# A change to a kernel

A Trainium2 kernel in raw Bass. Each change is traced through the code before it is run; then its result is given, and at the end why.

## The inputs

From the reference program:

~~~python
kernel_name = 'mk_adaln_ffn_d1_seqx_r2_e0f863'
~~~

The reference program's inputs, by name, type and shape:

~~~text
x: float32 [16, 512, 512]
itok_B_0_2: int32 [16]
L0_cond_W1: float32 [512, 128]
L0_cond_b1: float32 [128]
L0_cond_v: float32 [128]
L0_ffn_ln_gamma: float32 [512]
L0_ffn_ln_beta: float32 [512]
L0_ffn_fc1_q: int32 [512, 2048]
L0_ffn_fc1_scales: float32 [4, 2048]
L0_ffn_fc1_bias: float32 [2048]
L0_ffn_fc2_q: int32 [2048, 512]
L0_ffn_fc2_scales: float32 [16, 512]
L0_ffn_fc2_bias: float32 [512]
~~~

## The kernel

This version passes the check below. Parts that the changes do not touch are left out, as marked.

~~~python
from contextlib import ExitStack
import concourse.bass as bass
from concourse import mybir
ALU = mybir.AluOpType
ACT = mybir.ActivationFunctionType
AX_X = mybir.AxisListType.X
F32 = mybir.dt.float32
F32R = mybir.dt.float32r
I32 = mybir.dt.int32
P = 128
NEG = -1e30
EPS = 1e-5
def build(nc, x, itok, cond_w, cond_b, cond_v, gamma, beta, fc1_q, fc1_s, fc1_b, fc2_q, fc2_s, fc2_b, out):
    B, S, D = x.shape
    F = fc1_q.shape[1]
# ... lines 16 to 34 stand in the diff
        w2_lo = sb("w2_lo", [P, NF, D], F32R)
        wc_hi = sb("wc_hi", [P, ND, P], F32R)
        wc_lo = sb("wc_lo", [P, ND, P], F32R)
        hT_hi = sb("hT_hi", [P, ND, S], F32R)
        hT_lo = sb("hT_lo", [P, ND, S], F32R)
        xt = [sb(f"x{p}", [P, NJ, D]) for p in range(2)]
        scratch = sb("scratch", [P, NJ * SLOT])
        xs_hi = sb("xs_hi", [P, D], F32R)
        xs_lo = sb("xs_lo", [P, D], F32R)
        part_hi = sb("part_hi", [P, S], F32R)
        part_lo = sb("part_lo", [P, S], F32R)
        coef_hi = sb("coef_hi", [P, S], F32R)
# ... lines 47 to 65 stand in the diff
        bet = sb("bet", [P, ND])
        b1 = sb("b1", [P, NF])
        b1x = sb("b1x", [P, NF])
        tok_i = sb("tok_i", [P, B], I32)
        tok = sb("tok", [P, B])
        is0 = sb("is0", [P, B])
        is1 = sb("is1", [P, B])
        row_i = sb("row_i", [P, NJ], I32)
        row_f = sb("row_f", [P, NJ])
        row_a = sb("row_a", [P, NJ])
        row_b = sb("row_b", [P, NJ])
        par = sb("par", [P, B, 8])
        cur = sb("cur", [P, 8])
# ... lines 79 to 91 left out
        dcnt = small()
# ... lines 93 to 99 left out
        rstd = [small() for _ in range(2)]
        th = scratch[:, 0:S]
# ... lines 102 to 106 left out
        pooled = [scratch[:, J * SLOT:J * SLOT + D] for J in range(NJ)]
        wc_f = scratch[:, SLOT:SLOT + ND * P]
        def by_block(ap):
            return ap.rearrange("p (j n) -> p j n", j=NJ)
        def f32(ap):
            return ap.bitcast(F32)
        def bank(name):
            return ctx.enter_context(nc.psum_tensor(name, [P, 512], F32))
        z_ps = [bank(f"z_ps{r}") for r in range(NJ)]
        y_ps = [bank(f"y_ps{i}") for i in range(2)]
        a_ps = [bank(f"a_ps{i}") for i in range(2)]
        const_in = sem("const_in")
        bias_in = sem("bias_in")
        x_in = [sem(f"x_in{J}") for J in range(NJ)]
        stored = [sem(f"stored{J}") for J in range(NJ)]
        pool_const = sem("pool_const")
        pool_step = sem("pool_step")
# ... lines 124 to 133 stand in the diff
        b1_ready = sem("b1_ready")
        xt_tr = sem("xt_tr")
        xt_hi = sem("xt_hi")
        xt_ready = sem("xt_ready")
        at_done = sem("at_done")
        tanh_done = sem("tanh_done")
        sc_mm = sem("sc_mm")
        sc_ready = sem("sc_ready")
        args_ready = sem("args_ready")
        exp_done = sem("exp_done")
# ... lines 144 to 146 left out
        xs_used = sem("xs_used")
        usum_done = sem("usum_done")
        usum_ready = sem("usum_ready")
# ... lines 150 to 165 left out
        fc2_done = sem("fc2_done")
        final_done = sem("final_done")
        LAST = 2 * NF - 4
        PE_PLAN = {3: [("T", 0)], 4: [("AT", 0), ("T", 1)], 5: [("AT", 1), ("T", 2)], 6: [("AT", 2), ("T", 3)],
                   7: [("AT", 3)], 8: [("SC", 0)], 13: [("U", 0)], 14: [("U", 1), ("USUM", 0)], 15: [("U", 2)],
                   16: [("U", 3), ("DSUM", 0)], 17: [("PZ", 0)], 18: [("PZ", 1)], 19: [("PZ", 2)], 20: [("PZ", 3)]}
        ACT_PLAN = {3: [("XT", 0)], 4: [("XT", 1)], 5: [("XT", 2)], 6: [("XT", 3)], 7: [("TANH", 0)],
                    8: [("SC", 0)], 12: [("EXP", 0)], 16: [("U", 0)], 17: [("PZ", 0)], 18: [("PZ", 1)],
                    19: [("PZ", 2)], 20: [("PZ", 3)]}
        DVE_PLAN = {3: [("XT", 0)], 4: [("XT", 1)], 5: [("XT", 2)], 6: [("XT", 3)], 7: [("PAR", 0)],
# ... lines 176 to 184 stand in the diff
            x_dram = x.rearrange("b (j p) d -> (b j) p d", p=P)
            out_dram = out.rearrange("b (j p) d -> (b j) p d", p=P)
            def load_x(a, p):
                for J in range(NJ):
                    sp.dma_start(xt[p][:, J, :], x_dram[bass.ds(a * NJ + J, 1), :, :].rearrange("a p d -> p (a d)")).then_inc(x_in[J], 16)
            def store(b, p, J):
                sp.wait_ge(final_done, b * NJ + (J + 1))
                sp.dma_start(out_dram[bass.ds(b * NJ + J, 1), :, :].rearrange("a p d -> p (a d)"), xt[p][:, J, :]).then_inc(stored[J], 16)
            load_x(0, 0)
            sp.dma_start(wc_f.rearrange("p (c a) -> p c a", c=ND), cond_w.rearrange("(c p) a -> p c a", p=P)).then_inc(const_in, 16)
            sp.dma_start(b1c[:], cond_b.rearrange("(p o) -> p o", o=1)).then_inc(const_in, 16)
            sp.dma_start(v_col[:], cond_v.rearrange("(p o) -> p o", o=1)).then_inc(const_in, 16)
# ... lines 197 to 224 stand in the diff
                    store(b - 1, p, J)
                for J in range(NJ):
                    sp.wait_ge(stored[J], b * 16)
                    sp.dma_start(xt[p][:, J, :], x_dram[bass.ds((b + 1) * NJ + J, 1), :, :].rearrange("a p d -> p (a d)")).then_inc(x_in[J], 16)
            with sp.Fori(0, B // 2 - 1) as i:
                turn(i * 2 + 1, 0)
                turn(i * 2 + 2, 1)
            for b in (B - 2, B - 1):
                for J in range(NJ):
                    store(b, b % 2, J)
            for J in range(NJ):
                sp.wait_ge(stored[J], 16 * B)
        @block.gpsimd
        def _(pool):
            done = [0]
            def link(ins):
                done[0] += 1
                ins.then_inc(pool_const, 1)
                pool.wait_ge(pool_const, done[0])
            link(nc.gpsimd.memset(ident[:], 0.0))
            link(nc.gpsimd.affine_select(out=ident[:], in_=ident[:], compare_op=ALU.not_equal, fill=1.0, base=0,
                                         pattern=[[-1, P]], channel_multiplier=1))
            link(nc.gpsimd.memset(sgn[:], 0.0))
            link(nc.gpsimd.affine_select(out=sgn[:], in_=sgn[:], compare_op=ALU.is_ge, fill=1.0, base=0,
                                         pattern=[[-1, P]], channel_multiplier=1))
            link(nc.gpsimd.affine_select(out=sgn[:], in_=sgn[:], compare_op=ALU.is_ge, fill=-1.0, base=0,
                                         pattern=[[1, P]], channel_multiplier=-1))
            link(nc.gpsimd.memset(sgn_blk[:], 0.0))
            link(nc.gpsimd.memset(pen_sel[:], 0.0))
            link(nc.gpsimd.memset(pen_own[:], 0.0))
            for q in range(4):
                rows = slice(32 * q, 32 * q + 32)
                link(nc.gpsimd.affine_select(out=sgn_blk[rows, :], in_=sgn_blk[rows, :], compare_op=ALU.is_ge,
                                             fill=1.0, base=0, pattern=[[-1, NJ]], channel_multiplier=1))
                link(nc.gpsimd.affine_select(out=sgn_blk[rows, :], in_=sgn_blk[rows, :], compare_op=ALU.is_ge,
                                             fill=-1.0, base=0, pattern=[[1, NJ]], channel_multiplier=-1))
                link(nc.gpsimd.affine_select(out=pen_sel[rows, :], in_=pen_sel[rows, :], compare_op=ALU.is_equal,
                                             fill=NEG, base=0, pattern=[[1, NJ]], channel_multiplier=-1))
                link(nc.gpsimd.affine_select(out=pen_own[rows, :], in_=pen_own[rows, :], compare_op=ALU.not_equal,
                                             fill=NEG, base=0, pattern=[[1, NJ]], channel_multiplier=-1))
            link(nc.gpsimd.iota(row_i[:], pattern=[[P, NJ]], base=0, channel_multiplier=1))
            link(nc.gpsimd.memset(one_col, 1.0))
            assert done[0] == POOL_CONSTS
            def split_x(a, p, n):
# ... lines 269 to 275 stand in the diff
                nc.gpsimd.tensor_tensor(xs_lo[:], xt[p][:, J, :], f32(xs_hi[:]), ALU.subtract).then_inc(xs_ready, 1)
            def add_bias(a, p, J):
                pool.wait_ge(res_added, a * NJ + (J + 1))
                nc.gpsimd.tensor_tensor(xt[p][:, J, :], xt[p][:, J, :], b2h[:], ALU.add).then_inc(bias_added, 1)
            def stage_a(a, p, first=False):
                for n in range(8):
                    split_x(a, p, n)
                if first:
                    pool.wait_ge(bias_in, 16)
                    link(nc.gpsimd.tensor_scalar(b2h[:], b2h[:], 0.5, None, ALU.mult))
# ... lines 286 to 288 left out
            with pool.Fori(0, B // 2 - 1) as i:
                stage_a(i * 2 + 1, 1)
                stage_a(i * 2 + 2, 0)
            stage_a(B - 1, 1)
        @block.scalar
        def _(act):
            def copy(o, i):
                return nc.scalar.activation(o, i, ACT.Copy)
            def xt_hi_part(a, s):
                act.wait_ge(xt_tr, a * NJ + (s + 1))
                if s:
                    act.wait_ge(at_done, a * NJ + s)
                copy(part_hi[:], a_ps[0][:]).then_inc(xt_hi, 1)
            def tanh(a, _):
                act.wait_ge(at_done, a * NJ + NJ)
                nc.scalar.activation(th, a_ps[1][:], ACT.Tanh, bias=b1c[:, 0:1]).then_inc(tanh_done, 1)
            def scores(a, _):
                act.wait_ge(sc_mm, a + 1)
                copy(sc_row, a_ps[0][:]).then_inc(sc_ready, 1)
            def exps(a, _):
# ... lines 309 to 314 left out
            def u_hi_part(a, _):
                act.wait_ge(xs_used, a * 8 + NJ)
                copy(u_rows[:], a_ps[0][:]).then_inc(u_hi, 1)
            def pool_rows(a, J):
# ... lines 319 to 321 left out
                nc.scalar.activation(pooled[J], a_ps[J % 2][:], ACT.Copy, scale=c_row[:, J:J + 1]).then_inc(pooled_done, 1)
            def h_hi_part(a, c):
                if c == 0 and not (isinstance(a, int) and a == 0):
                    act.wait_ge(fc1_done, a * NF)
                act.wait_ge(h_tr, a * ND + (c + 1))
                copy(hT_hi[:, c, :], a_ps[c % 2][:]).then_inc(hT_hi_done, 1)
            steps = {"XT": xt_hi_part, "TANH": tanh, "SC": scores, "EXP": exps, "U": u_hi_part, "PZ": pool_rows}
            def silu(b, k):
                act.wait_ge(fc1_done, b * NF + (k + 1))
                if k >= 2 or not (isinstance(b, int) and b == 0):
                    act.wait_ge(split_done, b * NF + (k - 1))
                nc.scalar.activation(y_f[k % 2][:], y_ps[k % 2][:], ACT.Silu, bias=b1[:, k:k + 1]).then_inc(silu_done, 1)
            def ffn(b, with_a, first=False):
                for k in range(2):
                    if first:
                        silu(b, k)
                    else:
                        act.wait_ge(fc1_done, b * NF + (k + 1))
                        act.wait_ge(split_done, b * NF + (k - 1))
                        nc.scalar.activation(y_f[k % 2][:], y_ps[k % 2][:], ACT.Silu,
                                             bias=b1[:, k:k + 1]).then_inc(silu_done, 1)
                for h in range(LAST):
                    if h % 2 == 0:
                        silu(b, h // 2 + 2)
                    if with_a:
                        for name, n in ACT_PLAN.get(h, []):
                            steps[name](b + 1, n)
# ... lines 349 to 370 stand in the diff
            with act.Fori(1, B // 2 - 1) as i:
                ffn(i * 2, True)
                ffn(i * 2 + 1, True)
            ffn(B - 2, True)
            ffn(B - 1, False)
        @block.vector
        def _(dve):
            v = nc.vector
            done = [0]
            def link(ins):
                done[0] += 1
# ... lines 382 to 388 stand in the diff
            link(v.tensor_copy(wc_flat[0], wc_f))
            link(v.tensor_tensor(wc_flat[1], wc_f, f32(wc_flat[0]), ALU.subtract))
            link(v.tensor_copy(tok[:], tok_i[:]))
            link(v.tensor_scalar(is0[:], tok[:], 0.0, None, ALU.is_equal))
            link(v.tensor_scalar(is1[:], tok[:], 1.0, None, ALU.is_equal))
            link(v.tensor_tensor(par[:, :, 0], is1[:], is0[:], ALU.subtract))
            link(v.tensor_scalar(par[:, :, 1], tok[:], 0.0, NEG, ALU.not_equal, ALU.mult))
            link(v.tensor_scalar(par[:, :, 2], tok[:], 1.0, NEG, ALU.not_equal, ALU.mult))
            link(v.tensor_scalar(par[:, :, 3], par[:, :, 0], 0.0, NEG, ALU.not_equal, ALU.mult))
            dve.wait_ge(pool_const, POOL_CONSTS)
            link(v.tensor_copy(row_f[:], row_i[:]))
            link(v.tensor_scalar(row_a[:], row_f[:], float(S - 2), None, ALU.subtract))
            link(v.tensor_scalar(row_b[:], row_f[:], -1.0, 1.0, ALU.mult, ALU.add))
            for J in range(NJ):
                cnt = par[:, :, 4 + J]
                link(v.tensor_scalar(cnt, is0[:], row_a[:, J:J + 1], float(S - 1), ALU.mult, ALU.add))
                link(v.scalar_tensor_tensor(cnt, is1[:], row_b[:, J:J + 1], cnt, ALU.mult, ALU.add))
            v.tensor_copy(b1[:], b1x[:]).then_inc(consts_ready, 1)
            class Chain:
                def __init__(self, a):
                    self.base, self.n = a * A_STEPS, 0
# ... lines 410 to 413 left out
            def xt_lo_part(a, s, p, ch):
                dve.wait_ge(xt_hi, a * NJ + (s + 1))
                v.tensor_tensor(part_lo[:], a_ps[0][:], f32(part_hi[:]), ALU.subtract).then_inc(xt_ready, 1)
            def params(a, _, p, ch):
                flat = par[:].rearrange("p b k -> p (b k)")
                ch(v.tensor_copy(cur[:], flat[:, bass.ds(a * 8, 8)]))
                ch(v.tensor_scalar(pen_p[:], sgn[:], cur[:, 0:1], NEG, ALU.is_equal, ALU.mult))
                ch(v.tensor_scalar(pen_c[:], sgn_blk[:], cur[:, 0:1], NEG, ALU.is_equal, ALU.mult))
                ch(v.tensor_tensor(pen_c[:], pen_c[:], pen_own[:], ALU.min))
            def scans(a, _, p, ch):
# ... lines 424 to 428 left out
            def columns(a, _, p, ch):
                ch(v.tensor_reduce(blk_max[:], by_block(sc_row), AX_X, ALU.max))
                ch(v.tensor_tensor(by_block(th), by_block(sc_row), ident[:].rearrange("p (o n) -> p o n", o=1).to_broadcast([P, NJ, P]), ALU.mult))
                ch(v.tensor_reduce(s_col[:], by_block(th), AX_X, ALU.add))
                ch(v.tensor_tensor(e_arg[:], s_col[:], blk_max[:], ALU.subtract))
                ch(v.tensor_tensor(m_sel[:], blk_max[:], pen_sel[:], ALU.add))
                ch(v.tensor_reduce(m_col[:], m_sel[:], AX_X, ALU.max))
            def row_max(a, _, p, ch):
                ch(v.tensor_tensor(th, fwd[:, 0:S], bwd[:, 1:S + 1], ALU.max))
                ch(v.tensor_scalar(sc_row, fwd[:, 1:S + 1], cur[:, 1:2], None, ALU.add))
                ch(v.scalar_tensor_tensor(sc_row, bwd[:, 0:S], cur[:, 2:3], sc_row, ALU.add, ALU.max))
                ch(v.scalar_tensor_tensor(sc_row, th, cur[:, 3:4], sc_row, ALU.add, ALU.max))
            def exp_args(a, _, p, ch):
                ch(v.tensor_tensor(by_block(p_f), pen_p[:].rearrange("p (o n) -> p o n", o=1).to_broadcast([P, NJ, P]), by_block(sc_row), ALU.subtract))
                v.tensor_tensor(by_block(c_f), pen_c[:].rearrange("p (n o) -> p n o", o=1).to_broadcast([P, NJ, P]), by_block(sc_row),
                                ALU.subtract).then_inc(args_ready, 1)
            def split_e(a, _, p, ch):
                dve.wait_ge(exp_done, a * 6 + 1)
                flat = e_cols[:].rearrange("p l m -> p (l m)")
                def diag(q):
                    return flat[:, 32 * q:32 * q + (NJ - 1) * (P + 1) + 1:P + 1]
                ch(v.tensor_copy(diag(0), e_f[:]))
                ch(v.tensor_copy(diag(2), e_f[:]))
                ch(v.tensor_tensor(diag(1), e_f[:], f32(diag(0)), ALU.subtract))
                v.tensor_tensor(diag(3), e_f[:], f32(diag(0)), ALU.subtract).then_inc(e_ready, 1)
            def split_pc(a, _, p, ch):
                dve.wait_ge(exp_done, a * 6 + 6)
                ch(v.tensor_copy(part_hi[:], p_f))
                ch(v.tensor_tensor(part_lo[:], p_f, f32(part_hi[:]), ALU.subtract))
                ch(v.tensor_copy(coef_hi[:], c_f))
# ... lines 459 to 469 stand in the diff
                v.tensor_tensor(u_rows[64:, :], a_ps[0][64:, :], f32(u_rows[64:, :]), ALU.subtract).then_inc(u_ready, 1)
            def row_stats(a, J, p, ch):
                dve.wait_ge(pooled_done, a * NJ + (J + 1))
                ch(v.bn_stats(stats[:, J, :], pooled[J]))
                dve.wait_ge(xs_ready, a * 8 + (NJ + J + 1))
                v.tensor_tensor(xt[p][:, J, :], xt[p][:, J, :], pooled[J], ALU.add).then_inc(res_added, 1)
                ch(v.bn_aggr(mv[:, J, :], stats[:, J, :]))
            def row_rstd(a, _, p, ch):
                ch(v.tensor_scalar(ve[:], mv[:, :, 1], EPS, None, ALU.add))
                ch(v.tensor_scalar(rs_i[:].bitcast(I32), ve[:].bitcast(I32), 1, None, ALU.logical_shift_right))
                ch(v.tensor_scalar(rstd[0][:].bitcast(I32), rs_i[:].bitcast(I32), -1.0, float(0x5f3759df), ALU.mult, ALU.add))
                for n in range(3):
                    y, new = rstd[n % 2], rstd[(n + 1) % 2]
                    ch(v.tensor_tensor(nt[:], y[:], y[:], ALU.mult))
                    ch(v.scalar_tensor_tensor(nt[:], nt[:], -0.5, ve[:], ALU.mult, ALU.mult))
                    ch(v.scalar_tensor_tensor(new[:], nt[:], 1.5, y[:], ALU.add, ALU.mult))
            def normalise(a, _, p, ch):
                dve.wait_ge(res_added, a * NJ + NJ)
                for J in range(NJ):
                    v.tensor_scalar(pooled[J], pooled[J], mv[:, J, 0:1], rstd[1][:, J:J + 1], ALU.subtract,
                                    ALU.mult).then_inc(h_ready, 1)
            def h_lo_part(a, c):
                dve.wait_ge(hT_hi_done, a * ND + (c + 1))
                v.tensor_tensor(hT_lo[:, c, :], a_ps[c % 2][:], f32(hT_hi[:, c, :]), ALU.subtract).then_inc(hT_done, 1)
            steps = {"XT": xt_lo_part, "PAR": params, "SCAN": scans, "COLS": columns, "ROWMAX": row_max,
                     "ARGS": exp_args, "E": split_e, "PC": split_pc, "USUM": split_usum, "DSUM": row_scale,
                     "U": split_u, "LN": row_stats, "RSTD": row_rstd, "H": normalise}
            def split_y(b, k):
                dve.wait_ge(silu_done, b * NF + (k + 1))
                if k >= 2 or not (isinstance(b, int) and b == 0):
                    dve.wait_ge(fc2_done, b * NF + (k - 1))
                v.tensor_copy(y_hi[k % 2][:], y_f[k % 2][:]).then_inc(yhi_done, 1)
                dve.wait_ge(yhi_done, b * NF + (k + 1))
                v.tensor_tensor(y_lo[k % 2][:], y_f[k % 2][:], f32(y_hi[k % 2][:]), ALU.subtract).then_inc(split_done, 1)
            def finish(b, p):
                dve.wait_ge(fc2_done, b * NF + NF)
                for r in range(NJ):
                    dve.wait_ge(bias_added, b * NJ + (r + 1))
                    v.tensor_tensor(xt[p][:, r, :], z_ps[r][:], xt[p][:, r, :], ALU.add).then_inc(final_done, 1)
            def ffn(b, p, with_a):
                ch = Chain(b + 1)
                split_y(b, 0)
                for h in range(2 * NF - 3):
                    if h % 2 == 0:
                        split_y(b, h // 2 + 1)
                    if with_a:
                        for name, n in DVE_PLAN.get(h, []):
                            steps[name](b + 1, n, 1 - p, ch)
                if with_a:
                    assert ch.n == A_STEPS, ch.n
# ... lines 520 to 551 stand in the diff
                ffn(i * 2, 0, True)
                ffn(i * 2 + 1, 1, True)
            ffn(B - 2, 0, True)
            ffn(B - 1, 1, False)
        @block.tensor
# ... lines 557 to 581 stand in the diff
            def u_sum(a, L, p):
                if L == 0:
                    pe.wait_ge(e_ready, a + 1)
                pe.wait_ge(xs_ready, a * 8 + (L + 1))
                mm(a_ps[0][:], e_cols[:, L, :], xs_hi[:], start=(L == 0), stop=False)
# ... lines 587 to 603 stand in the diff
                if J == 0:
                    pe.wait_ge(u_ready, a + 1)
                elif J == 1:
                    pe.wait_ge(c_ready, a + 1)
                else:
                    pe.wait_ge(pooled_done, a * NJ + (J - 1))
                pe.wait_ge(xs_ready, a * 8 + (NJ + J + 1))
                mm(o, part_hi[:, cols], xs_hi[:], start=True, stop=False)
                mm(o, part_hi[:, cols], xs_lo[:], start=False, stop=False)
                mm(o, part_lo[:, cols], xs_hi[:], start=False, stop=False).then_inc(xs_used, 1)
                mm(o, coef_hi[:, cols], u_rows[:], start=False, stop=False)
                mm(o, coef_lo[:, cols], u_rows[:], start=False, stop=True).then_inc(pz_done, 1)
            def transpose_h(a, c):
                if c == 0:
                    pe.wait_ge(h_ready, a * NJ + NJ)
                if c >= 2:
                    pe.wait_ge(hT_done, a * ND + (c - 1))
                for J in range(NJ):
                    last = nc.tensor.transpose(a_ps[c % 2][:, J * P:(J + 1) * P], pooled[J][:, c * P:(c + 1) * P], ident[:])
                last.then_inc(h_tr, 1)
            steps = {"T": transpose_x, "AT": project, "SC": scores, "U": u_sum, "USUM": e_sums, "DSUM": p_sums,
                     "PZ": pool_block}
            def fc1(b, k):
                if k < 2:
                    pe.wait_ge(hT_done, b * ND + ND)
                if k >= 2 or not (isinstance(b, int) and b == 0):
                    pe.wait_ge(silu_done, b * NF + (k - 1))
                o, cols = y_ps[k % 2][:], slice(k * P, (k + 1) * P)
                for c in range(ND):
                    mm(o, w1_hi[:, c, cols], hT_hi[:, c, :], start=(c == 0), stop=False)
                    mm(o, w1_hi[:, c, cols], hT_lo[:, c, :], start=False, stop=False)
# ... lines 635 to 642 stand in the diff
                    mm(z_ps[r][:], y_hi[k % 2][:, rows], w2_hi[:, k, :], start=(k == 0), stop=False)
                    mm(z_ps[r][:], y_hi[k % 2][:, rows], w2_lo[:, k, :], start=False, stop=False)
                    last = mm(z_ps[r][:], y_lo[k % 2][:, rows], w2_hi[:, k, :], start=False, stop=(k == NF - 1))
                last.then_inc(fc2_done, 1)
            def ffn(b, p, with_a):
                for h in range(LAST):
                    if h % 2 == 0:
                        fc1(b, h // 2 + 2)
                    else:
                        fc2(b, h // 2)
                    if with_a:
                        for name, n in PE_PLAN.get(h, []):
                            steps[name](b + 1, n, 1 - p)
                if with_a:
                    transpose_h(b + 1, 0)
                    transpose_h(b + 1, 1)
                fc2(b, NF - 2)
                if with_a:
                    transpose_h(b + 1, 2)
                    transpose_h(b + 1, 3)
                fc2(b, NF - 1)
                if with_a:
                    fc1(b + 1, 0)
# ... lines 666 to 683 stand in the diff
            ffn(0, 0, True)
            ffn(1, 1, True)
            with pe.Fori(1, B // 2 - 1) as i:
                ffn(i * 2, 0, True)
                ffn(i * 2 + 1, 1, True)
            ffn(B - 2, 0, True)
            ffn(B - 1, 1, False)
_INS = ['x', 'itok_B_0_2', 'L0_cond_W1', 'L0_cond_b1', 'L0_cond_v', 'L0_ffn_ln_gamma', 'L0_ffn_ln_beta',
        'L0_ffn_fc1_q', 'L0_ffn_fc1_scales', 'L0_ffn_fc1_bias', 'L0_ffn_fc2_q', 'L0_ffn_fc2_scales',
        'L0_ffn_fc2_bias']
def kernel(**inputs):
# ... lines 695 to 700 left out
    for name in _INS:
        a = _np.ascontiguousarray(inputs[name])
        arrays[f"in_{name}_dram"] = a
        args.append(nc.dram_tensor(f"in_{name}_dram", a.shape, _mybir.dt.from_np(a.dtype), kind="ExternalInput").ap())
    shape = arrays["in_x_dram"].shape
    args.append(nc.dram_tensor("out_0_dram", shape, _mybir.dt.float32, kind="ExternalOutput").ap())
# ... lines 707 to 709 left out
~~~

## The check

Each version is built for the chip and then run in the instruction-level simulator with its race detector on. The run must end, and the outputs must be finite and agree with the reference within bounds. A version can fail by a data race, a semaphore race, a deadlock, NaN or inf, wrong values, a read of memory that it has not written, or a refusal by the build. The simulator fills memory that was never written with NaN and refuses most reads of bytes that still belong to an earlier tile.

## Change 1, to the kernel above

~~~diff
--- before.py
+++ after.py
@@ -16,19 +16,21 @@
     NJ = S // P
     ND = D // P
     NF = F // P
-    UNIT = 512
-    NQ = F // UNIT
+    NG = NF // ND
     assert cond_w.shape == [D, P] or tuple(cond_w.shape) == (D, P)
     assert S == 512 and D == 512 and NJ == 4 and ND == 4 and NF == 16 and B % 2 == 0
-    NPREP = ND * NQ + NF
     SLOT = 514
     POOL_CONSTS = 26
-    A_STEPS = 47
+    A_STEPS = 49
     with ExitStack() as ctx:
         def sb(name, shape, dt=F32):
             return ctx.enter_context(nc.sbuf_tensor(name, shape, dt))
         def sem(name):
             return ctx.enter_context(nc.semaphore(name))
+        with ExitStack() as raw:
+            q1, s1, q2, s2 = (raw.enter_context(nc.sbuf_tensor(name, shape, dt)) for name, shape, dt in (
+                ("fc1_codes", [P, ND, F], I32), ("fc1_scaled", [P, ND, F], F32),
+                ("fc2_codes", [P, NF, D], I32), ("fc2_scaled", [P, NF, D], F32)))
         w1_hi = sb("w1_hi", [P, ND, F], F32R)
         w1_lo = sb("w1_lo", [P, ND, F], F32R)
         w2_hi = sb("w2_hi", [P, NF, D], F32R)
@@ -47,19 +49,18 @@
         coef_lo = sb("coef_lo", [P, S], F32R)
         e_cols = sb("e_cols", [P, NJ, P], F32R)
         u_rows = sb("u_rows", [P, D], F32R)
-        u_sums = sb("u_sums", [P, 2], F32R)
+        u_sums = sb("u_sums", [P, P], F32R)
         y_f = [sb(f"y_f{i}", [P, S]) for i in range(2)]
         y_hi = [sb(f"y_hi{i}", [P, S], F32R) for i in range(2)]
         y_lo = [sb(f"y_lo{i}", [P, S], F32R) for i in range(2)]
         b2h = sb("b2h", [P, D])
-        stage_s = [y_f[0], y_f[1], b2h, sb("stage_s3", [P, UNIT])]
         ident = sb("ident", [P, P])
         v_bc = sb("v_bc", [P, P])
         sgn = sb("sgn", [P, P])
         sgn_blk = sb("sgn_blk", [P, NJ])
         pen_sel = sb("pen_sel", [P, NJ])
         pen_own = sb("pen_own", [P, NJ])
-        ones2 = sb("ones2", [P, 2], F32R)
+        ones = sb("ones", [P, P], F32R)
         b1c = sb("b1c", [P, 1])
         v_col = sb("v_col", [P, 1])
         gam = sb("gam", [P, ND])
@@ -124,10 +125,8 @@
         dve_const = sem("dve_const")
         dve_step = sem("dve_step")
         consts_ready = sem("consts_ready")
-        q_in = [sem(f"q_in{j}") for j in range(4)]
-        s_in = [sem(f"s_in{j}") for j in range(4)]
+        w_in = [sem(f"w_in{g}") for g in range(2 * ND)]
         wf_ready = sem("wf_ready")
-        wg_ready = sem("wg_ready")
         whi_ready = sem("whi_ready")
         w_ready = sem("w_ready")
         beta_done = sem("beta_done")
@@ -176,9 +175,18 @@
                     8: [("SCAN", 0)], 9: [("COLS", 0)], 10: [("ROWMAX", 0)], 11: [("ARGS", 0)], 12: [("E", 0)],
                     13: [("PC", 0)], 14: [("USUM", 0)], 16: [("DSUM", 0), ("U", 0)], 17: [("LN", 0)],
                     18: [("LN", 1)], 19: [("LN", 2)], 20: [("LN", 3)], 21: [("RSTD", 0)], 22: [("H", 0)]}
-        def in_order(plan):
-            return [step for h in sorted(plan) for step in plan[h]]
-        stage_q = [xt[1][:, j, :] for j in range(4)]
+        def in_order(plan, units=()):
+            out = list(dict(units).get("first", []))
+            for h in sorted(plan):
+                for step in plan[h]:
+                    out += [step] + list(dict(units).get(step, []))
+            return out
+        DVE_UNITS = {("XT", 3): [("D", 0)], ("ARGS", 0): [("D", 1), ("D", 2)], ("PC", 0): [("L", 0), ("D", 3)],
+                     ("DSUM", 0): [("L", 1)], ("U", 0): [("L", 2)], ("LN", 0): [("D", 4)], ("LN", 1): [("L", 3)],
+                     ("LN", 2): [("D", 5)], ("H", 0): [("L", 4), ("D", 6), ("L", 5), ("D", 7), ("L", 6), ("L", 7)]}
+        ACT_UNITS = {("SC", 0): [("H", 0)], ("EXP", 0): [("H", 1), ("H", 2)], ("U", 0): [("H", 3)],
+                     ("PZ", 2): [("H", 4)], ("PZ", 3): [("H", 5)]}
+        PE_UNITS = {("SC", 0): [("B", 0), ("B", 1), ("B", 2)], ("U", 3): [("B", 3)]}
         block = ctx.enter_context(nc.Block())
         @block.sync
         def _(sp):
@@ -197,28 +205,15 @@
             sp.dma_start(gam[:], gamma.rearrange("(c p) -> p c", p=P), allow_slow_non_contiguous=True).then_inc(const_in, 16)
             sp.dma_start(bet[:], beta.rearrange("(c p) -> p c", p=P), allow_slow_non_contiguous=True).then_inc(const_in, 16)
             sp.dma_start(b1x[:], fc1_b.rearrange("(c p) -> p c", p=P), allow_slow_non_contiguous=True).then_inc(const_in, 16)
+            sp.dma_start(b2h[:], fc2_b.rearrange("(o d) -> o d", o=1).to_broadcast([P, D])).then_inc(bias_in, 16)
             sp.dma_start(tok_i[:], itok.rearrange("(o d) -> o d", o=1).to_broadcast([P, B])).then_inc(const_in, 16)
-            def load_unit(i, j, q_src, s_src, wait):
-                if wait is not None:
-                    sp.wait_ge(w_ready, i * 4 + (j - 3))
-                    sp.wait_ge(beta_done, wait)
-                sp.dma_start(stage_q[j].bitcast(I32), q_src).then_inc(q_in[j], 16)
-                sp.dma_start(stage_s[j][:], s_src.to_broadcast([P, UNIT])).then_inc(s_in[j], 16)
-            def load_w1(i, wait):
-                for j in range(NQ):
-                    load_unit(i, j, fc1_q[bass.ds(i * P, P), j * UNIT:(j + 1) * UNIT],
-                              fc1_s[bass.ds(i, 1), j * UNIT:(j + 1) * UNIT], i * 4 + (j - 3) if wait else None)
-            def load_w2(i):
-                for j in range(4):
-                    load_unit(i + ND, j, fc2_q[bass.ds((i * 4 + j) * P, P), :],
-                              fc2_s[bass.ds(i * 4 + j, 1), :], ND * NQ)
-            load_w1(0, False)
-            with sp.Fori(1, ND) as i:
-                load_w1(i, True)
-            with sp.Fori(0, NF // 4) as i:
-                load_w2(i)
-            sp.wait_ge(w_ready, NPREP)
-            sp.dma_start(b2h[:], fc2_b.rearrange("(o d) -> o d", o=1).to_broadcast([P, D])).then_inc(bias_in, 16)
+            for c in range(ND):
+                sp.dma_start(q1[:, c, :], fc1_q[c * P:(c + 1) * P, :]).then_inc(w_in[c], 16)
+                sp.dma_start(s1[:, c, :], fc1_s[c:c + 1, :].to_broadcast([P, F])).then_inc(w_in[c], 16)
+            for g in range(ND):
+                rows = slice(g * NG, (g + 1) * NG)
+                sp.dma_start(q2[:, rows, :], fc2_q[g * NG * P:(g + 1) * NG * P, :].rearrange("(k p) d -> p k d", p=P)).then_inc(w_in[ND + g], 16)
+                sp.dma_start(s2[:, rows, :], fc2_s[rows, :].rearrange("(o k) d -> o k d", o=1).to_broadcast([P, NG, D])).then_inc(w_in[ND + g], 16)
             load_x(1, 1)
             def turn(b, p):
                 for J in range(NJ):
@@ -269,7 +264,8 @@
                 J = n % NJ
                 if n < NJ:
                     pool.wait_ge(x_in[J], a * 16 + 16)
-                pool.wait_ge(xs_used, a * 8 + n)
+                if n or not isinstance(a, int) or a:
+                    pool.wait_ge(xs_used, a * 8 + n)
                 nc.gpsimd.tensor_tensor(xs_hi[:], xt[p][:, J, :], one_col[:, 0:1].to_broadcast([P, D]),
                                         ALU.mult).then_inc(pool_step, 1)
                 pool.wait_ge(pool_step, a * 8 + (n + 1))
@@ -349,22 +345,23 @@
                 if with_a:
                     for c in range(ND):
                         h_hi_part(b + 1, c)
-            def split_w(i, j, dst):
-                act.wait_ge(wg_ready, i * 4 + (j + 1))
-                copy(dst, stage_s[j][:]).then_inc(whi_ready, 1)
-            w1_flat = w1_hi[:].rearrange("p c f -> p (c f)")
-            w2_flat = w2_hi[:].rearrange("p c f -> p (c f)")
+            def w_hi_part(g, _):
+                act.wait_ge(wf_ready, g + 1)
+                if g < ND:
+                    nc.scalar.activation(w1_hi[:, g, :], s1[:, g, :], ACT.Copy, scale=gam[:, g:g + 1]).then_inc(whi_ready, 1)
+                else:
+                    rows = slice((g - ND) * NG, (g - ND + 1) * NG)
+                    nc.scalar.activation(w2_hi[:, rows, :], s2[:, rows, :], ACT.Copy, scale=0.5).then_inc(whi_ready, 1)
             act.wait_ge(consts_ready, 1)
-            for name, n in in_order(ACT_PLAN):
-                steps[name](0, n)
+            for name, n in in_order(ACT_PLAN, ACT_UNITS):
+                if name == "H":
+                    w_hi_part(n, 0)
+                else:
+                    steps[name](0, n)
             for c in range(ND):
                 h_hi_part(0, c)
-            with act.Fori(0, ND) as i:
-                for j in range(NQ):
-                    split_w(i, j, w1_flat[:, bass.ds(i * F + j * UNIT, UNIT)])
-            with act.Fori(0, NF // 4) as i:
-                for j in range(4):
-                    split_w(i + ND, j, w2_flat[:, bass.ds((i * 4 + j) * D, D)])
+            w_hi_part(6, 0)
+            w_hi_part(7, 0)
             act.wait_ge(b1_ready, 1)
             ffn(0, True, True)
             ffn(1, True)
@@ -382,7 +379,7 @@
                 ins.then_inc(dve_const, 1)
                 dve.wait_ge(dve_const, done[0])
             link(v.memset(f32(e_cols[:]), 0.0))
-            link(v.memset(f32(ones2[:]), 1.0))
+            link(v.memset(f32(ones[:]), 1.0))
             dve.wait_ge(const_in, 16 * 7)
             link(v.tensor_copy(v_bc[:], v_col[:, 0:1].to_broadcast([P, P])))
             wc_flat = [t[:].rearrange("p c a -> p (c a)") for t in (wc_hi, wc_lo)]
@@ -459,11 +456,13 @@
                 v.tensor_tensor(coef_lo[:], c_f, f32(coef_hi[:]), ALU.subtract).then_inc(pc_ready, 1)
             def split_usum(a, _, p, ch):
                 dve.wait_ge(usum_done, a + 1)
-                ch(v.tensor_copy(u_sums[:], a_ps[1][:, 0:2]))
-                v.tensor_tensor(u_sums[64:, :], a_ps[1][64:, 0:2], f32(u_sums[64:, :]), ALU.subtract).then_inc(usum_ready, 1)
+                ch(v.tensor_copy(u_sums[:], a_ps[1][:, 0:P]))
+                v.tensor_tensor(u_sums[64:, :], a_ps[1][64:, 0:P], f32(u_sums[64:, :]), ALU.subtract).then_inc(usum_ready, 1)
             def row_scale(a, _, p, ch):
                 dve.wait_ge(dsum_done, a + 1)
-                ch(v.tensor_tensor(dcnt[:], a_ps[1][:, 2:2 + 2 * NJ:2], cur[:, 4:4 + NJ], ALU.mult))
+                ch(v.tensor_tensor(by_block(th), by_block(a_ps[1][:]), ident[:].rearrange("p (o n) -> p o n", o=1).to_broadcast([P, NJ, P]), ALU.mult))
+                ch(v.tensor_reduce(dcnt[:], by_block(th), AX_X, ALU.add))
+                ch(v.tensor_tensor(dcnt[:], dcnt[:], cur[:, 4:4 + NJ], ALU.mult))
                 v.reciprocal(c_row[:], dcnt[:]).then_inc(c_ready, 1)
             def split_u(a, _, p, ch):
                 dve.wait_ge(u_hi, a + 1)
@@ -520,32 +519,34 @@
                     for c in range(ND):
                         h_lo_part(b + 1, c)
                 finish(b, p)
-            def prep(i, j, hi, lo, scale):
-                q = stage_q[j]
-                dve.wait_ge(q_in[j], i * 16 + 16)
-                dve.wait_ge(s_in[j], i * 16 + 16)
-                v.scalar_tensor_tensor(q, q.bitcast(I32), -128.0, stage_s[j][:], ALU.add, ALU.mult).then_inc(wf_ready, 1)
-                dve.wait_ge(wf_ready, i * 4 + (j + 1))
-                v.tensor_scalar(stage_s[j][:], q, scale, None, ALU.mult).then_inc(wg_ready, 1)
-                dve.wait_ge(whi_ready, i * 4 + (j + 1))
-                v.tensor_tensor(lo, stage_s[j][:], f32(hi), ALU.subtract).then_inc(w_ready, 1)
+            def w_views(g):
+                if g < ND:
+                    return q1[:, g, :], s1[:, g, :], w1_hi[:, g, :], w1_lo[:, g, :], gam[:, g:g + 1]
+                rows = slice((g - ND) * NG, (g - ND + 1) * NG)
+                return tuple(t[:, rows, :].rearrange("p k d -> p (k d)") for t in (q2, s2, w2_hi, w2_lo)) + (0.5,)
+            def dequantise(g):
+                q, sc, _, _, _ = w_views(g)
+                dve.wait_ge(w_in[g], 32)
+                v.scalar_tensor_tensor(sc, q, -128.0, sc, ALU.add, ALU.mult).then_inc(wf_ready, 1)
+            def w_lo_part(g):
+                _, wf, hi, lo, factor = w_views(g)
+                dve.wait_ge(whi_ready, g + 1)
+                if g < ND:
+                    dve.wait_ge(beta_done, g + 1)
+                v.scalar_tensor_tensor(lo, wf, factor, f32(hi), ALU.mult, ALU.subtract).then_inc(w_ready, 1)
             ch = Chain(0)
-            for name, n in in_order(DVE_PLAN):
-                steps[name](0, n, 0, ch)
+            for name, n in in_order(DVE_PLAN, DVE_UNITS):
+                if name == "D":
+                    dequantise(n)
+                elif name == "L":
+                    w_lo_part(n)
+                else:
+                    steps[name](0, n, 0, ch)
+                if (name, n) == ("L", 3):
+                    link(v.tensor_reduce(b1x[:], y_ps[0][:, 0:ND * NF].rearrange("p (c k) -> p k c", c=ND), AX_X, ALU.add))
+                    v.tensor_tensor(b1[:], b1[:], b1x[:], ALU.add).then_inc(b1_ready, 1)
             for c in range(ND):
                 h_lo_part(0, c)
-            flat = [t[:].rearrange("p c f -> p (c f)") for t in (w1_hi, w1_lo, w2_hi, w2_lo)]
-            with dve.Fori(0, ND) as i:
-                for j in range(NQ):
-                    at = bass.ds(i * F + j * UNIT, UNIT)
-                    prep(i, j, flat[0][:, at], flat[1][:, at], gam[:, bass.ds(i, 1)])
-            dve.wait_ge(beta_done, ND * NQ)
-            link(v.tensor_reduce(b1x[:], y_ps[0][:, 0:ND * NF].rearrange("p (c k) -> p k c", c=ND), AX_X, ALU.add))
-            v.tensor_tensor(b1[:], b1[:], b1x[:], ALU.add).then_inc(b1_ready, 1)
-            with dve.Fori(0, NF // 4) as i:
-                for j in range(4):
-                    at = bass.ds((i * 4 + j) * D, D)
-                    prep(i + ND, j, flat[2][:, at], flat[3][:, at], 0.5)
             ffn(0, 0, True)
             ffn(1, 1, True)
             with dve.Fori(1, B // 2 - 1) as i:
@@ -557,25 +558,24 @@
         def _(pe):
             mm = nc.tensor.matmul
             def transpose_x(a, s, p):
-                pe.wait_ge(x_in[s], a * 16 + 16)
+                if s == 0:
+                    for J in range(NJ):
+                        pe.wait_ge(x_in[J], a * 16 + 16)
                 if s:
                     pe.wait_ge(xt_ready, a * NJ + s)
                 elif not isinstance(a, int):
                     pe.wait_ge(hT_done, a * ND - 1)
-                for c in range(ND):
-                    last = nc.tensor.transpose(a_ps[0][:, c * P:(c + 1) * P], xt[p][:, s, c * P:(c + 1) * P], ident[:])
+                for J in range(NJ):
+                    last = nc.tensor.transpose(a_ps[0][:, J * P:(J + 1) * P], xt[p][:, J, s * P:(s + 1) * P], ident[:])
                 last.then_inc(xt_tr, 1)
             def project(a, s, p):
                 pe.wait_ge(xt_ready, a * NJ + (s + 1))
                 if s == 0 and not isinstance(a, int):
                     pe.wait_ge(hT_done, a * ND)
-                o = a_ps[1][:, s * P:(s + 1) * P]
-                for c in range(ND):
-                    cols = slice(c * P, (c + 1) * P)
-                    mm(o, wc_hi[:, c, :], part_hi[:, cols], start=(c == 0), stop=False)
-                    mm(o, wc_hi[:, c, :], part_lo[:, cols], start=False, stop=False)
-                    last = mm(o, wc_lo[:, c, :], part_hi[:, cols], start=False, stop=(c == ND - 1))
-                last.then_inc(at_done, 1)
+                o = a_ps[1][:]
+                mm(o, wc_hi[:, s, :], part_hi[:], start=(s == 0), stop=False)
+                mm(o, wc_hi[:, s, :], part_lo[:], start=False, stop=False)
+                mm(o, wc_lo[:, s, :], part_hi[:], start=False, stop=(s == ND - 1)).then_inc(at_done, 1)
             def scores(a, _, p):
                 pe.wait_ge(tanh_done, a + 1)
                 mm(a_ps[0][:], v_bc[:], th, start=True, stop=True).then_inc(sc_mm, 1)
@@ -587,17 +587,15 @@
                 mm(a_ps[0][:], e_cols[:, L, :], xs_lo[:], start=False, stop=(L == NJ - 1)).then_inc(xs_used, 1)
             def e_sums(a, _, p):
                 for L in range(NJ):
-                    last = mm(a_ps[1][:, 0:2], e_cols[:, L, :], ones2[:], start=(L == 0), stop=(L == NJ - 1))
+                    last = mm(a_ps[1][:, 0:P], e_cols[:, L, :], ones[:], start=(L == 0), stop=(L == NJ - 1))
                 last.then_inc(usum_done, 1)
             def p_sums(a, _, p):
                 pe.wait_ge(pc_ready, a + 1)
                 pe.wait_ge(usum_ready, a + 1)
-                for J in range(NJ):
-                    o, cols = a_ps[1][:, 2 + 2 * J:4 + 2 * J], slice(J * P, (J + 1) * P)
-                    mm(o, part_hi[:, cols], ones2[:], start=True, stop=False)
-                    mm(o, part_lo[:, cols], ones2[:], start=False, stop=False)
-                    mm(o, coef_hi[:, cols], u_sums[:], start=False, stop=False)
-                    last = mm(o, coef_lo[:, cols], u_sums[:], start=False, stop=True)
+                mm(a_ps[1][:], ones[:], part_hi[:], start=True, stop=False)
+                mm(a_ps[1][:], ones[:], part_lo[:], start=False, stop=False)
+                mm(a_ps[1][:], u_sums[:], coef_hi[:], start=False, stop=False)
+                last = mm(a_ps[1][:], u_sums[:], coef_lo[:], start=False, stop=True)
                 last.then_inc(dsum_done, 1)
             def pool_block(a, J, p):
                 o, cols = a_ps[J % 2][:], slice(J * P, (J + 1) * P)
@@ -635,8 +633,10 @@
                     last = mm(o, w1_lo[:, c, cols], hT_hi[:, c, :], start=False, stop=(c == ND - 1))
                 last.then_inc(fc1_done, 1)
             def fc2(b, k):
+                if isinstance(b, int) and b == 0 and k % NG == 0:
+                    pe.wait_ge(w_ready, ND + k // NG + 1)
                 pe.wait_ge(split_done, b * NF + (k + 1))
-                if k == 0:
+                if k == 0 and not (isinstance(b, int) and b == 0):
                     pe.wait_ge(final_done, b * NJ)
                 for r in range(NJ):
                     rows = slice(r * P, (r + 1) * P)
@@ -666,18 +666,20 @@
                     fc1(b + 1, 1)
             pe.wait_ge(consts_ready, 1)
             pe.wait_ge(pool_const, POOL_CONSTS)
-            for name, n in in_order(PE_PLAN):
-                steps[name](0, n, 0)
+            def times_beta(c):
+                pe.wait_ge(wf_ready, c + 1)
+                for k in range(NF):
+                    last = mm(y_ps[0][:, c * NF + k:c * NF + k + 1], s1[:, c, k * P:(k + 1) * P], bet[:, c:c + 1],
+                              start=True, stop=True)
+                last.then_inc(beta_done, 1)
+            for name, n in in_order(PE_PLAN, PE_UNITS):
+                if name == "B":
+                    times_beta(n)
+                else:
+                    steps[name](0, n, 0)
             for c in range(ND):
                 transpose_h(0, c)
-            with pe.Fori(0, ND) as i:
-                for j in range(NQ):
-                    pe.wait_ge(wf_ready, i * 4 + (j + 1))
-                    for t in range(UNIT // P):
-                        last = mm(y_ps[0][:, bass.ds(i * NF + (j * 4 + t), 1)], stage_q[j][:, t * P:(t + 1) * P],
-                                  bet[:, bass.ds(i, 1)], start=True, stop=True)
-                    last.then_inc(beta_done, 1)
-            pe.wait_ge(w_ready, NPREP)
+            pe.wait_ge(w_ready, ND)
             pe.wait_ge(b1_ready, 1)
             fc1(0, 0)
             fc1(0, 1)
~~~

### Trace

1. The hunks in order:
- Constants: `NG = NF // ND` = 4, `A_STEPS` 47 to 49. A nested `raw` stack holds `q1, s1, q2, s2`, each 32 KiB per partition, and closes before `w1_hi`.
- `u_sums` and `ones` become `[P, P]`. `stage_s` goes.
- Semaphores: `w_in[0..7]` replace `q_in`/`s_in`. `wg_ready` goes.
- `in_order` takes `units`. `DVE_UNITS`, `ACT_UNITS`, `PE_UNITS` are new.
- SP: whole-group weight DMAs into `q1..s2`, and `b2h` is loaded early.
- Pool: `split_x` skips one wait for `xs_used`.
- ACT: `w_hi_part` is interleaved, with groups 6 and 7 after `h_hi_part(0, c)`.
- DVE: `split_usum` and `row_scale` are widened. `dequantise` and `w_lo_part` are interleaved with the steps of row 0.
- PE: `transpose_x`, `project`, `e_sums`, `p_sums` are reshaped. `fc2` waits per group. `times_beta` is new.

2. Do the freed `raw` tensors clash with later ones? The stack closes before `w1_hi` is made. With stack-like reuse, `w1_hi` takes `q1`'s bytes, `w1_lo` takes `s1`'s, `w2_hi` takes `q2`'s and `w2_lo` takes `s2`'s, since all are 32 KiB. For group g, `dequantise` reads q and writes sc, then increments `wf_ready`. ACT waits `wf_ready, g + 1` and writes hi over q. DVE waits `whi_ready, g + 1` and `beta_done, g + 1`, then writes lo over sc in place, element by element. Each overlay is ordered under that placement. The allocator itself is not printed.

3. Are the DMAs complete before use? `w_in[c]` receives two increments of 16 and `dve.wait_ge(w_in[g], 32)` needs both in full. Groups 4..7 use `w_in[ND + g]`, and 2 * ND = 8 semaphores exist. The Trainium skill says that only the full count means all data landed, and 32 over two DMAs is the full count. `const_in` gets wc, b1c, v_col, gam, bet, b1x and tok_i, which is 7 transfers and matches `16 * 7`. Closed.

4. Pool: for a = 0, n = 0 the removed wait asked for `xs_used` >= 0, which always holds. Closed.

5. Is the new projection right? `transpose_x` with s puts feature chunk s of all four token blocks into `a_ps[0]`. `project` adds chunk s into all 512 columns of `a_ps[1]`, with start only at s = 0 and stop at s = 3. Nothing else starts a group in that bank between AT0 and AT3, and the T steps use `a_ps[0]`. ACT rewrites `part_hi` for s only after `at_done` s. `transpose_x` for s waits `xt_ready` s. Closed.

6. Are the sums right? `p_sums` takes `ones` [128, 128] as stationary and `part_hi` [128, 512] as moving, so each row of `a_ps[1]` holds the column sums. `u_sums` has equal columns, so its product with `coef_hi` is likewise the same in each row. `row_scale` masks with `ident` and reduces, so `dcnt[p, J]` is column J*128+p. Two `ch` calls are added, so 47 + 2 = 49. `ones` is written by `link(v.memset(f32(ones[:]), 1.0))` before `consts_ready`. The output is 512 fp32, one bank. Closed.

7. `times_beta` writes 64 single-column results to `y_ps[0]`. DVE reads them after L3, which waited `beta_done` >= 4. PE writes `y_ps[0]` again in `fc1(0, 0)` only after `b1_ready`. The two engines do not meet in the bank.

8. The order of the prologue on each engine, from the plans with their units:
- DVE: XT0..3, D0, PAR, SCAN, COLS, ROWMAX, ARGS, D1, D2, E, PC, L0, D3, USUM, DSUM, L1, U, L2, LN0, D4, LN1, L3, LN2, D5, LN3, RSTD, H, L4, D6, L5, D7, L6, L7, then `h_lo_part(0, 0..3)`.
- ACT: XT0..3, TANH, SC, H0, EXP, H1, H2, U, H3, PZ0, PZ1, PZ2, H4, PZ3, H5, then `h_hi_part(0, 0..3)`, then `w_hi_part(6)` and `w_hi_part(7)`.
- PE: T and AT steps, SC, B0, B1, B2, U0, U1, USUM, U2, U3, B3, DSUM, PZ0..3, then `transpose_h(0, 0..3)`.

9. Can the first units stall? H0 needs `wf_ready` 1, and D0 precedes PAR. B1 and B2 need 2 and 3; D1 and D2 follow ARGS, which needs ACT's SC but not EXP. L0 needs `whi_ready` 1 and `beta_done` 1, from H0 and B0. B3 and H3 need `wf_ready` 4, given by D3 right after L0. No cycle.

10. The middle: L1 and L2 need `whi_ready` 2 and 3, from H1 and H2 around EXP. H4 sits before PZ3 and needs `wf_ready` 5, from D4 after LN0, which needs only `pooled_done` 1. L3 needs `whi_ready` 4 and `beta_done` 4; H3 and B3 are already passed. H5 needs `wf_ready` 6, from D5 after LN2, which needs `pooled_done` 3. All are satisfied.

11. The end: after normalise, L4 waits `whi_ready` 5 (H4) and L5 waits 6 (H5), both reached. D6 and D7 need only DMAs. Then L6 executes `dve.wait_ge(whi_ready, g + 1)` with g = 6, so 7. Increments of `whi_ready` so far are H0..H5, six. Who supplies the seventh? Only `w_hi_part(6, 0)`, placed on ACT after the loop over `h_hi_part(0, c)`.

12. Can ACT leave that loop? `h_hi_part(0, 0)` and `(0, 1)` wait `h_tr` 1 and 2. PE supplies these, since `transpose_h` at c = 0 waits `h_ready` 4 (DVE's H is done) and c = 1 has no further wait. `h_hi_part(0, 2)` waits `act.wait_ge(h_tr, a * ND + (c + 1))`, which is 3. PE's `transpose_h(0, 2)` first executes `pe.wait_ge(hT_done, a * ND + (c - 1))`, which is 1.

13. Who increments `hT_done`? `h_lo_part` on DVE alone, in `v.tensor_tensor(hT_lo[:, c, :], ...).then_inc(hT_done, 1)`. DVE's first such call stands after L6 and L7. Is there an earlier increment or a clear that might pass the wait? No printed line gives one, and `hT_done` is 0 in row 0. The loop is closed: DVE at L6 waits for ACT's group 6, ACT waits for `h_tr` 3, PE waits for `hT_done` 1, and DVE would supply that only after L6. Each engine's waits are taken in program order, so no timing avoids it.

14. The remaining places. `fc2` for row 0 waits `w_ready` 5, 6, 7, 8 at k = 0, 4, 8, 12, but PE never reaches it. `b2h` is loaded once and Pool waits `bias_in` 16 before scaling it. The early `load_x(1, 1)` no longer shares `xt[1]` with staging. The unlinked copy into `b1` is ordered before the later add through `consts_ready`, ACT and `whi_ready`. `row_scale` writes `th`, which overlaps `pooled[0]`; the first lines of `pool_rows` are left out, so its order against that write cannot be read.

15. The certain fault is the cycle of steps 11 to 13, met on every schedule in the prologue before any FFN work. The overlay of step 2 and the unseen lines of step 14 are only possible concerns and rank below it. The forecast is a deadlock among DVE, ACT and PE.

Verdict before the run: it deadlocks (chance of passing: 3 in 100).

### Result

The version failed with a semaphore race.

~~~text
SemaphoreRace: SP (I-80) increments semaphore 102:x_in0 from 16 to 32 and is not ordered after Pool (I-348)'s wait for it >= 16, which can be met by SP (I-52) (incremented it to 16) and also by this update: on hardware the wait may pass after either.
~~~

## Trying a fix

SP's I-80 is the second load of block 0, from `load_x(1, 1)`: it takes `x_in0` from 16 to 32. I-52 is its load in `load_x(0, 0)`; Pool's I-348 is row 0's `pool.wait_ge(x_in[J], a * 16 + 16)`. The change removed `sp.wait_ge(w_ready, NPREP)`, after which `load_x(1, 1)` used to come, so nothing now orders the second increment after that wait or the first load. PE's row-0 waits on all four `x_in[J]` are exposed alike. SP must wait for 16 on each `x_in[J]`; this orders the second increments after the counted ones for both readers. The trace's cycle in steps 11 to 13 remains behind it: ACT's groups 6 and 7 must precede its `h_hi_part` loop, since D6 and D7 need nothing from that loop.

~~~diff
--- before.py
+++ after.py
@@ -215,4 +215,6 @@
                 sp.dma_start(q2[:, rows, :], fc2_q[g * NG * P:(g + 1) * NG * P, :].rearrange("(k p) d -> p k d", p=P)).then_inc(w_in[ND + g], 16)
                 sp.dma_start(s2[:, rows, :], fc2_s[rows, :].rearrange("(o k) d -> o k d", o=1).to_broadcast([P, NG, D])).then_inc(w_in[ND + g], 16)
+            for J in range(NJ):
+                sp.wait_ge(x_in[J], 16)
             load_x(1, 1)
             def turn(b, p):
@@ -359,8 +361,8 @@
                 else:
                     steps[name](0, n)
+            w_hi_part(6, 0)
+            w_hi_part(7, 0)
             for c in range(ND):
                 h_hi_part(0, c)
-            w_hi_part(6, 0)
-            w_hi_part(7, 0)
             act.wait_ge(b1_ready, 1)
             ffn(0, True, True)
~~~

The four SP waits put each increment to 32 after the increment to 16 that Pool and PE count. H5 precedes groups 6 and 7 on ACT, so L5 passes, D7 gives `wf_ready` 8, and L6 and L7 get `whi_ready` 7 and 8 before `h_lo_part`. No semaphore total changes and no tensor is added. The remaining risks are the placement of the freed `raw` tensors and the left-out lines around `th`; both look ordered, so a pass is likely. Chance of passing: 83 in 100.

The patched version passed the check.

The pass confirms both edits together; neither was tested alone, and the patched version was not run on a chip. The waits cure the race, but no second load of `x` can now be in flight beside its first. "ACT's groups 6 and 7 must precede its `h_hi_part` loop" is too strong: `w_lo_part` of groups 6 and 7 could instead follow DVE's `h_lo_part` loop. "SP must wait for 16 on each `x_in[J]`" is too strong as well: a wait that orders the second loads after Pool's and PE's row-0 waits, as the removed one did, would also be safe.

## Why change 1 failed

A DMA increment that a `>=` wait for DMA increments did not count is safe only when ordered after the wait or after the counted increments. `NPREP`, 32, gave the first: DVE reached it after row 0's wait for `xs_ready` 8. The Trainium skill's DMA page says two DMAs in flight on one semaphore can fill a count early; a chip could read stale `xt[0]`. For the cycle: no engine may wait on what stands behind its own wait.

The trace in hindsight. Step 14 fell short: "The early `load_x(1, 1)` no longer shares `xt[1]` with staging." It checked the buffer and not the semaphore. Step 1 had listed the new SP DMAs but not the deleted wait for `w_ready`. Step 3 counted `w_in` and `const_in` and skipped `x_in`. Step 2 gives every group a wait for `beta_done`, but `if g < ND` limits it to groups 0 to 3. Step 10 puts H1 and H2 "around EXP", but both follow it; and LN0, said to need only `pooled_done` 1, also waits for `xs_ready` 5, which PZ0 on PE already needs. These slips do not touch the cycle.

The cycle in steps 11 to 13 recounts correctly and is a second fault in the printed lines, but it was not run alone, and the one failing run reported only the race. Step 15 named this cycle as the certain fault and forecast a deadlock, though SP issues the second load without a wait, while DVE must pass all of row 0's steps before L6.

To carry over. When a change removes waits from a DMA-issuing queue, list every later DMA those waits held back, and check whether its semaphore is shared with an earlier load whose completion it is not ordered after and whose wait on another engine may still be pending.
